# A change to a kernel

A Trainium2 kernel in Tile. Each change is traced through the code before it is run; then its result is given, and at the end why.

## The inputs

The reference program's inputs, by name, type and shape:

~~~text
x: float32 [3125, 64]
src: int32 [100000]
dst: int32 [100000]
edge_attr_64: float32 [100000, 64]
edge_type_8: int32 [100000]
edge_weight: float32 [100000]
L0_gnn_W0: float32 [64, 64]
L0_gnn_b0: float32 [64]
L0_gnn_a0: float32 [1, 128]
L0_gnn_ab0: float32 [1]
L0_gnn_W1: float32 [64, 64]
L0_gnn_b1: float32 [64]
L0_gnn_a1: float32 [1, 128]
L0_gnn_ab1: float32 [1]
L0_gnn_W2: float32 [64, 64]
L0_gnn_b2: float32 [64]
L0_gnn_a2: float32 [1, 128]
L0_gnn_ab2: float32 [1]
L1_gnn_u: float32 [16, 64]
L1_gnn_W1a: float32 [128, 128]
L1_gnn_b1a: float32 [128]
L1_gnn_W1b: float32 [128, 64]
L1_gnn_b1b: float32 [64]
L1_gnn_W2a: float32 [192, 128]
L1_gnn_b2a: float32 [128]
L1_gnn_W2b: float32 [128, 64]
L1_gnn_b2b: float32 [64]
L2_gnn_weight: float32 [8, 64, 64]
L2_gnn_self_loop_w: float32 [64, 64]
L3_gnn_W1p: float32 [128, 64]
L3_gnn_b1p: float32 [128]
L3_gnn_W1n: float32 [128, 64]
L3_gnn_b1n: float32 [128]
L3_gnn_W2p: float32 [64, 128]
L3_gnn_b2p: float32 [64]
L3_gnn_W2n: float32 [64, 128]
L3_gnn_b2n: float32 [64]
~~~

## The kernel

This version passes the check below. Parts that the changes do not touch are left out, as marked.

~~~python
from contextlib import ExitStack
import concourse.bass as bass
import concourse.tile as tile
from concourse import mybir
from concourse.bass import ds
from concourse.masks import make_identity
from concourse._compat import with_exitstack
F32 = mybir.dt.float32
BF = mybir.dt.bfloat16
F16 = mybir.dt.float16
I32 = mybir.dt.int32
U16 = mybir.dt.uint16
AF = mybir.ActivationFunctionType
OP = mybir.AluOpType
AX = mybir.AxisListType
PSUM = bass.MemoryType.PSUM
DRAM = bass.MemoryType.DRAM
N, D, E, R, H = 3125, 64, 100000, 8, 128
P = 128
T = 25
NP = T * P
EP, EC = 125, 800
W, NT = 8, 3
NW = (N + W - 1) // W
CAP = NT * P
G = 4
KEYS = T * W
BLK = 32
# ... lines 29 to 34 stand in the diff
DW = 64
NPAIR = NP * NP
NA = NPAIR + E
SPAN = 64
NQ1, NQ2 = 16, 2
SC1 = 450
# ... lines 41 to 46 stand in the diff
    return bass.IndirectOffsetOnAxis(ap=ap, axis=0)
def bc(a, *shape):
    return a.to_broadcast(list(shape))
def row_bc(v, n):
    return v.rearrange("(o f) -> o f", o=1).to_broadcast([P, n])
def col(v):
    return v.rearrange("(f o) -> f o", o=1)
def raise_flag(k, pool, x, p=P):
    nc = k.nc
    f = pool.tile([P, 1], F32, name="flg", tag="flg", bufs=2)
    nc.vector.tensor_reduce(f[:p], x, axis=AX.X, op=OP.max)
    nc.vector.tensor_tensor(k.flag[:p], k.flag[:p], f[:p], op=OP.max)
def pow2_scale(k, pool, pp, bound, name):
    nc = k.nc
    b = pool.tile([1, 1], F32, name=name + "_b")
    e = pool.tile([1, 1], I32, name=name + "_e")
    s = pool.tile([1, 2], I32, name=name + "_s")
    nc.vector.tensor_scalar(b, bound, 2.0**-60, 2.0**100, op0=OP.max, op1=OP.min)
    nc.vector.tensor_scalar(e, b.bitcast(I32), 0x7F800000, None, op0=OP.bitwise_and)
    nc.vector.tensor_scalar(s[:, 0:1], e, -1.0, float((254 + 13) << 23), op0=OP.mult, op1=OP.add)
    nc.vector.tensor_scalar(s[:, 1:2], e, float(13 << 23), None, op0=OP.subtract)
    ps = pp.tile([P, 512], F32, name="pt")
    nc.tensor.matmul(ps[:, :2], k.ones[0:1, :], s.bitcast(F32), start=True, stop=True)
    o = pool.tile([P, 2], F32, name=name)
    nc.vector.tensor_copy(o, ps[:, :2])
    return o
def all_max(k, pool, pp, x, name):
# ... lines 74 to 77 left out
    nc.vector.tensor_reduce(m, pt[:1, :P], axis=AX.X, op=OP.max)
    return m
def load_chunk(k, t, src, g, eng):
    nc = k.nc
    lo = g * GW
    n = min(GW, N - lo)
    full = n // P
    if full:
        eng.dma_start(t[:, :full, :], src[lo : lo + full * P, :].rearrange("(t p) f -> p t f", p=P))
    if n % P:
        nc.vector.memset(t[:, full, :], 0.0)
        eng.dma_start(t[: n % P, full, :], src[lo + full * P : lo + n, :])
def store_chunk(nc, dst, x, t0, n):
    lo = t0 * P
    m = min(n * P, N - lo)
    full = m // P
    if full:
        nc.sync.dma_start(dst[lo : lo + full * P, :].rearrange("(t p) f -> p t f", p=P), x[:, :full, :])
    if m % P:
        nc.sync.dma_start(dst[lo + full * P : lo + m, :], x[: m % P, full, :])
def transpose_chunk(k, pp, dst, src, nf, n):
    nc = k.nc
    for c0 in range(0, n, 4):
        c1 = min(n, c0 + 4)
        pt = pp.tile([P, 512], F32, name="pt")
        for j in range(c0, c1):
            nc.tensor.transpose(pt[:nf, (j - c0) * P : (j - c0 + 1) * P], src[:, j, :], k.ident)
        nc.scalar.copy(dst[:nf, c0 * P : c1 * P], pt[:nf, : (c1 - c0) * P])
def layer_norm(k, sp, x, y):
    nc = k.nc
    n = x.shape[1]
# ... lines 109 to 111 left out
    nc.vector.tensor_tensor(y, x, y, op=OP.add)
    nc.vector.tensor_reduce(m, y, axis=AX.X, op=OP.add)
    nc.vector.tensor_scalar(m, m, 1.0 / D, None, op0=OP.mult)
    nc.vector.tensor_tensor(y, y, bc(m.unsqueeze(2), P, n, D), op=OP.subtract)
    nc.scalar.activation(q, y, AF.Square)
    nc.vector.tensor_reduce(v, q, axis=AX.X, op=OP.add)
    nc.scalar.activation(v, v, AF.Sqrt, bias=k.eps, scale=1.0 / D)
    nc.vector.reciprocal(v, v)
    nc.vector.tensor_tensor(x, y, bc(v.unsqueeze(2), P, n, D), op=OP.mult)
def edge_slots(k, A, sp, pp):
    nc = k.nc
    XW = EC + CAP - BLK
    raw = {}
    for n, q in (("dst", nc.sync), ("src", nc.scalar), ("edge_type_8", nc.sync)):
        t = sp.tile([EP, XW], I32, name="raw_" + n)
        raw[n] = t
        nc.gpsimd.memset(t[96:EP, EC:], 4095 if n == "dst" else 0)
        q.dma_start(t[: EP - 1], view(A[n], 0, [[EC, EP - 1], [1, XW]]))
        q.dma_start(t[EP - 1 :, :EC], view(A[n], (EP - 1) * EC, [[EC, 1], [1, EC]]))
    dst, src, ty = raw["dst"], raw["src"], raw["edge_type_8"]
    nb = EC // BLK
    tau = sp.tile([EP, G * P], U16, name="tau")
    nc.vector.tensor_copy(tau, k.wrow[:EP])
    bf = sp.tile([EP, nb], F32, name="bf")
    bi = sp.tile([EP, nb], I32, name="bi")
    nc.vector.tensor_scalar(bi, dst[:, 0:EC:BLK], 3, None, op0=OP.logical_shift_right)
    nc.vector.tensor_copy(bf, bi)
    one = sp.tile([EP, 1], BF, name="one")
    nc.vector.memset(one, 1.0)
    ind = sp.tile([EP, nb, G * P], BF, name="ind")
    for j in range(nb):
        nc.vector.tensor_scalar(ind[:, j, :], tau, bf[:, j : j + 1], None, op0=OP.is_gt)
    pk = sp.tile([EP, XW], I32, name="pk")
    tb = sp.tile([EP, XW], I32, name="tb")
# ... lines 146 to 149 left out
    for q in range(5):
        (nc.sync, nc.scalar)[q % 2].dma_start(
            k.xt[q * 625 : (q + 1) * 625, :].rearrange("(p b) c -> p b c", b=nb),
            view(pk, q * 25 * pst, [[pst, 25], [BLK, nb], [1, CAP]]),
        )
    pc = pp.tile([P, 512], F32, name="pt")
    for g in range(G):
        for j in range(nb):
            nc.tensor.matmul(pc[:, g : g + 1], ind[:, j, g * P : (g + 1) * P], one, start=(j == 0), stop=(j == nb - 1))
    cnt = sp.tile([P, G], F32, name="blk")
    nc.vector.tensor_scalar(cnt, pc[:, :G], 1.0, 1.0, op0=OP.max, op1=OP.subtract)
    ci = sp.tile([P, G], I32, name="blki")
# ... lines 162 to 168 stand in the diff
        for g in range(G):
            nc.tensor.transpose(ps[:, g * P : (g + 1) * P], sl[:, g, b * P : (b + 1) * P].bitcast(F32), k.ident)
        nc.scalar.copy(xs[:, :, b].bitcast(F32), ps)
    F = G * P * NT
    xf = xs.rearrange("p w b -> p (w b)")
    t1 = sp.tile([P, F], I32, name="t1")
    t2 = sp.tile([P, F], I32, name="t2")
    t3 = sp.tile([P, F], I32, name="t3")
    inv = sp.tile([P, F], BF, name="inv")
    w3 = lambda a: a.rearrange("p (w b) -> p w b", b=NT)
    nc.vector.tensor_scalar(t3, xf, 127, None, op0=OP.bitwise_and)
    nc.scalar.copy(k.slf, t3)
# ... lines 181 to 184 left out
    nc.vector.tensor_tensor(w3(inv), w3(t2), bc(k.wrow.unsqueeze(2), P, G * P, NT), op=OP.not_equal)
    nc.vector.tensor_scalar(inv, inv, 255.0, None, op0=OP.mult)
    nc.vector.tensor_tensor(k.key, t1, inv, op=OP.max)
    nv = sp.tile([P, 1], F32, name="nv")
    nc.vector.tensor_reduce(nv, inv, axis=AX.X, op=OP.add)
    ps = pp.tile([P, 512], F32, name="pt")
    nc.tensor.matmul(ps[:, 0:1], k.ones128, nv, start=True, stop=True)
    nc.vector.tensor_scalar(nv, ps[:, 0:1], float(255 * (F * P - E)), None, op0=OP.not_equal)
    nc.vector.tensor_tensor(k.flag, k.flag, nv, op=OP.max)
    nc.vector.tensor_scalar(t2, xf, 16, 0x700, op0=OP.logical_shift_right, op1=OP.bitwise_and)
    t4 = sp.tile([P, F], U16, name="t4")
    nc.vector.tensor_scalar(t4, t2, 16256.0, None, op0=OP.add)
    for q, t in enumerate((k.slf, k.key, t4.bitcast(BF))):
        nc.scalar.dma_start(k.fields[q], t)
def slot_iotas(k, pool):
    nc = k.nc
    it = pool.tile([P, KEYS, 2], I32, name="it")
    k.ioa, k.iob = pool.tile([P, P, 2], BF, name="ioa"), pool.tile([P, KEYS, 2], BF, name="iob")
    nc.gpsimd.iota(it, pattern=[[1, KEYS], [0, 2]], base=0, channel_multiplier=0)
    nc.vector.tensor_copy(k.iob, it)
    nc.vector.tensor_copy(k.ioa, k.iob[:, :P, :])
def one_hots(k, ap, o, sl, key):
    nc = k.nc
    v = lambda t, n: bc(t[:, o : o + 6].rearrange("p (j u) -> p j u", u=2).unsqueeze(2), P, 3, n, 2)
    a = ap.tile([P, 3, P, 2], BF, name="oa")
    b = ap.tile([P, 3, KEYS, 2], BF, name="ob")
    nc.vector.tensor_tensor(a, v(sl, P), bc(k.ioa.unsqueeze(1), P, 3, P, 2), op=OP.is_equal)
    nc.vector.tensor_tensor(b, v(key, KEYS), bc(k.iob.unsqueeze(1), P, 3, KEYS, 2), op=OP.is_equal)
    return a, b, v
def window_products(k, ps, a, b):
    for t in range(6):
        k.nc.tensor.matmul(
            ps[:, t // 3].rearrange("p s d -> p (s d)"), a[:, t // 2, :, t % 2], b[:, t // 2, :, t % 2], start=(t % 3 == 0), stop=(t % 3 == 2)
        )
def pair_counts(k, C, ap, pp):
    nc = k.nc
    ng = (NW + 1) // 2
    for g in range(ng):
# ... lines 223 to 231 stand in the diff
    f = [a3.tile([P, G * P * NT], BF, name=f"fld{q}", bufs=1) for q in range(3)]
    for q in range(3):
        nc.scalar.dma_start(f[q], k.fields[q])
    slot_iotas(k, k.sidx)
    stage = None
    for g in range(ng):
        a, b, v = one_hots(k, ap, 6 * g, f[0], f[1])
        a4 = ap.tile([P, 3, P, 2], BF, name="oc")
        nc.vector.tensor_tensor(a4, a, v(f[2], P), op=OP.mult)
        ps = pp.tile([P, 2, T, W], F32, name="pc")
        window_products(k, ps, a4, b)
        gg = g % 8
        if gg == 0:
            stage = a3.tile([P, T, P], U16, name="stage")
        nc.scalar.copy(stage[:, :, 16 * gg : 16 * gg + 16].rearrange("p s (w d) -> p w s d", d=W), ps)
        if gg == 7 or g == ng - 1:
            if gg < 7:
                nc.vector.memset(stage[:, :, 16 * (gg + 1) :], 0)
            nc.sync.dma_start(k.td[g // 8], stage.rearrange("p s d -> p (s d)"))
        yield
def to_columns(k, sp, pp, v, pad, out):
    nc = k.nc
    nf = E // P
    nb = nf // P
# ... lines 256 to 262 stand in the diff
    nc.scalar.dma_start(t[rb : rb + 1, nb, :tl], v[nf * P :].rearrange("(r e) -> r e", r=1))
    f = t
    if not isf:
        f = sp.tile([P, nb + 1, P], F32, name="ec_f", bufs=2)
        nc.scalar.copy(f, t)
    for b0 in range(0, nb + 1, 4):
        w = min(4, nb + 1 - b0)
        ps = pp.tile([P, 512], F32, name="pt")
        for b in range(w):
            nc.tensor.transpose(ps[:, b * P : (b + 1) * P], f[:, b0 + b, :], k.ident)
        lo, hi = b0 * P, min(NTL, (b0 + w) * P)
        nc.scalar.copy(out[:, lo:hi], ps[:, : hi - lo])
def zero_chunk(i):
    return min(T - 1, ((i + 1) * N // NTL + 100) // P)
# ... lines 277 to 291 stand in the diff
    nc.vector.tensor_copy(k.w0, row)
    ps = pp.tile([P, 512], F32, name="pt")
    nc.tensor.matmul(ps[:, :NG], k.ones[0:1, :], row, start=True, stop=True)
# ... lines 295 to 314 stand in the diff
    nc.scalar.dma_start(k.dld, dl)
    nc.scalar.dma_start(k.wcd, wc.rearrange("p a b -> p (a b)"))
def pair_tables(k, A, sp, pp):
    nc = k.nc
    XW = EC + SPAN
    r = {}
    for n in ("src", "dst"):
        t = sp.tile([EP, XW], I32, name="pt_" + n)
        r[n] = t
        nc.gpsimd.memset(t[0:1, :SPAN], -1)
        nc.scalar.dma_start(t[0:1, SPAN:], view(A[n], 0, [[EC, 1], [1, EC]]))
        nc.scalar.dma_start(t[1:], view(A[n], EC - SPAN, [[EC, EP - 1], [1, XW]]))
    w = sp.tile([EP, EC], F32, name="pt_w")
    nc.scalar.dma_start(w, A["edge_weight"].rearrange("(p c) -> p c", p=EP))
    src, dst = r["src"], r["dst"]
    key = sp.tile([EP, XW], I32, name="pkey")
    k0 = sp.tile([EP, XW], U16, name="k0")
    k1 = sp.tile([EP, XW], U16, name="k1")
    nc.vector.tensor_scalar(key, dst, 15, 12, op0=OP.bitwise_and, op1=OP.logical_shift_left)
    nc.vector.tensor_tensor(key, key, src, op=OP.bitwise_or)
    nc.vector.tensor_scalar(key, key, 0xFFFF, None, op0=OP.bitwise_and)
    nc.vector.tensor_copy(k0, key)
    nc.vector.tensor_copy(k1[:, : XW - 1], k0[:, 1:])
    pr = pp.tile([EP, 2, 512], F32, name="pr", bufs=1)
    for d in range(1, SPAN + 1):
        eq = sp.tile([EP, EC], BF, name="eq", bufs=3)
        o = k0[:, SPAN - d : XW - d] if d % 2 == 0 else k1[:, SPAN - 1 - d : XW - 1 - d]
        nc.vector.tensor_tensor(eq, k0[:, SPAN:], o, op=OP.is_equal)
        for h in range(2):
            nc.tensor.matmul(pr[:, h, : EC // 2], k.identb[:EP, :EP], eq[:, h * 400 : (h + 1) * 400], start=(d == 1), stop=(d == SPAN))
    fl = sp.tile([EP, EC], F32, name="fl")
    nc.vector.tensor_tensor(fl, dst[:, SPAN:], dst[:, SPAN - 1 : XW - 1], op=OP.is_lt)
    raise_flag(k, sp, fl, EP)
    nc.vector.tensor_tensor(fl, dst[:, SPAN:], dst[:, :EC], op=OP.is_equal)
    raise_flag(k, sp, fl, EP)
    rec = sp.tile([EP, EC, 4], F32, name="rec_")
    rank = rec[:, :, 1]
# ... lines 352 to 358 stand in the diff
    nc.vector.scalar_tensor_tensor(rec[:, :, 0], sf, float(NP), df, op0=OP.mult, op1=OP.add)
    tri = sp.tile([EP, EC], I32, name="tri", tag="tri")
    trf = sp.tile([EP, EC], F32, name="trf")
    nc.gpsimd.iota(tri, pattern=[[1, EC]], base=NPAIR, channel_multiplier=EC)
# ... lines 363 to 374 stand in the diff
    nc.vector.tensor_scalar(m1, m1, 8.0, None, op0=OP.mult)
    sc = pow2_scale(k, sp, pp, m1, "wsc_")
    nc.vector.tensor_copy(k.wsc, sc)
    nc.scalar.activation(rec[:, :, 2], w, AF.Copy, scale=k.wsc[:EP, 0:1])
    t = sp.tile([EP, EC], I32, name="tri", tag="tri")
    s_, d_ = src[:, SPAN:], dst[:, SPAN:]
    parts = ((d_, OP.logical_shift_right, 7, P * NP), (s_, OP.bitwise_and, 127, NP), (s_, OP.logical_shift_right, 7, P), (d_, OP.bitwise_and, 127, 1))
    for a, (x, o0, c0, m) in enumerate(parts):
        nc.vector.tensor_scalar(t, x, c0, None, op0=o0)
        if a == 0:
            nc.vector.tensor_scalar(rec[:, :, 3], t, float(m), None, op0=OP.mult)
# ... lines 386 to 392 stand in the diff
        for q in range(0, nq, 8):
            m8 = sp.tile([EP, 8], F32, name="m8", bufs=2)
            nc.vector.max(m8, fl)
            n = min(8, nq - q)
# ... lines 397 to 418 stand in the diff
        av = sp.tile([P, step, 4], F16, name="av")
        nc.gpsimd.dma_start(ai[:, :n], k.aic[:, j0 : j0 + n])
        nc.gpsimd.dma_start(av[:, :n].rearrange("p c f -> p (c f)"), k.avc[:, 4 * j0 : 4 * (j0 + n)])
        for j in range(n):
            e = min(P, E - (j0 + j) * P)
            i = nc.gpsimd.indirect_dma_start(out=k.ad, out_offset=at(ai[:e, j : j + 1]), in_=av[:e, j, :], in_offset=None).ins
            z0 = k.zero_upto(zero_chunk(j0 + j - 1)) if k.scat else 0
            z1 = k.zero_upto(zero_chunk(j0 + j))
            tc.declare_no_dep(i, group="zero", keep=k.zeros[z0:z1], reason="its chunks are zero by then")
            if k.scat:
                tc.declare_no_dep(i, group="scat", reason="the pairs are distinct")
            tc.add_to_no_dep_group("scat", i)
            k.scat.append(i)
def shared_pairs(k, ap):
    nc, tc = k.nc, k.tc
    first = True
    for rk, nq in ((1, NQ1), (2, NQ2)):
        t = lambda n, s, d: ap.tile(s, d, name=f"{n}{rk}")
        pos, val = t("pos", [EP, nq], F32), t("val", [EP, nq], F32)
        ii, g = t("ii", [EP, nq], I32), t("g", [EP, nq, 4], F32)
        nc.vector.tensor_scalar(val, k.dpos[rk], 0.5, None, op0=OP.is_gt)
        nc.vector.tensor_scalar(pos, k.dpos[rk], 1.0, 0.0, op0=OP.subtract, op1=OP.max)
        nc.vector.tensor_scalar(ii, pos, k.base[:, 1:2], None, op0=OP.add)
        for c in range(nq):
            nc.gpsimd.indirect_dma_start(out=g[:, c, :], out_offset=None, in_=k.rec, in_offset=at(ii[:, c : c + 1]))
        if rk == 2:
            ti, tv, t2, tq = t("ti", [EP, nq], I32), t("tv", [EP, nq], U16), t("t2", [EP, nq], U16), t("tq", [EP, nq], F32)
            nc.vector.tensor_copy(ti, g[:, :, 3])
            tf = k.td.rearrange("b p (c o) -> (b p c) o", o=1)
            for c in range(nq):
                nc.gpsimd.indirect_dma_start(out=tv[:, c : c + 1], out_offset=None, in_=tf, in_offset=at(ti[:, c : c + 1]))
# ... lines 450 to 453 left out
        tri, trf, m, ix = t("tri", [EP, nq], I32), t("trf", [EP, nq], F32), t("m", [EP, nq], F32), t("ix", [EP, nq], I32)
        nc.gpsimd.iota(tri, pattern=[[1, nq]], base=NPAIR, channel_multiplier=EC)
        nc.vector.tensor_copy(trf, tri)
        nc.vector.tensor_tensor(m, g[:, :, 0], trf, op=OP.subtract)
        nc.vector.tensor_tensor(m, m, val, op=OP.mult)
        nc.vector.tensor_tensor(ix, m, trf, op=OP.add)
        a, b = t("a", [EP, nq, 4], F16), t("b", [EP, nq, 4], F16)
        for c in range(nq):
            i = nc.gpsimd.indirect_dma_start(out=a[:, c, :], out_offset=None, in_=k.ad, in_offset=at(ix[:, c : c + 1])).ins
            if first:
                for j in k.zeros + k.scat:
                    tc.add_manual_dep(i, j.name, mybir.DependencyInfo(mybir.DependencyClass.Sync, mybir.DependencyReason.DATA), reason="all pairs are written")
                first = False
        for s in range(2):
            q, y = t("q", [EP, nq], F32), t("y", [EP, nq], F32)
            nc.vector.tensor_tensor(q, a[:, :, 2 * s], a[:, :, 2 * s + 1], op=OP.add)
            nc.vector.tensor_scalar(y, g[:, :, 2], 1.0 - 2 * s, 0.0, op0=OP.mult, op1=OP.max)
            nc.vector.tensor_tensor(q, q, y, op=OP.add)
            nc.vector.tensor_copy(b[:, :, 2 * s], q)
            nc.vector.tensor_tensor(b[:, :, 2 * s + 1], q, b[:, :, 2 * s], op=OP.subtract)
        for c in range(nq):
            nc.gpsimd.indirect_dma_start(out=k.ad, out_offset=at(ix[:, c : c + 1]), in_=b[:, c, :], in_offset=None)
def gat_weights(k, pool, pp, A, l):
    nc = k.nc
    Wt, b, a, ab = (A[f"L0_gnn_{n}{l}"] for n in ("W", "b", "a", "ab"))
    wb = pool.tile([D, D + 1], F32, name="wb")
    av = pool.tile([D, D + 2], F32, name="gav")
# ... lines 481 to 483 left out
    nc.scalar.dma_start(av[:, D : D + 2], a.rearrange("o (s f) -> f (o s)", f=D))
    nc.scalar.dma_start(abt[D : D + 1, :], col(ab))
    nc.vector.tensor_copy(av[:, :D], k.ident[:D, :D])
    pw = pp.tile([P, 512], F32, name="pz")
    nc.tensor.matmul(pw[: D + 1, : D + 2], wb, av, start=True, stop=True)
    wa = pool.tile([D + 1, D + 2], F32, name=f"wa{l}")
    nc.vector.tensor_copy(wa, pw[: D + 1, : D + 2])
    nc.vector.tensor_tensor(wa[D : D + 1, D + 1 :], wa[D : D + 1, D + 1 :], abt[D : D + 1, :], op=OP.add)
    return wa
def project(k, sp, pp, wa, hc, g, Z, adr):
    nc = k.nc
    pz = pp.tile([P, 512], F32, name="pz")
    for c0 in range(0, GD, 2):
        c1 = min(GD, c0 + 2)
# ... lines 498 to 500 left out
        for j in range(c0, c1):
            nc.tensor.transpose(pt[:D, (j - c0) * P : (j - c0 + 1) * P], hc[:, j, :], k.ident)
        nc.scalar.copy(hT[:D, : (c1 - c0) * P], pt[:D, : (c1 - c0) * P])
        for j in range(c0, c1):
            nc.tensor.matmul(pz[:, j * 66 : (j + 1) * 66], hT[:, (j - c0) * P : (j - c0 + 1) * P], wa, start=True, stop=True)
    nc.scalar.copy(Z[:, g * GD : (g + 1) * GD, :], pz[:, : GD * 66].rearrange("p (t f) -> p t f", f=66))
    nc.sync.dma_start(adr[g : g + 1, :].rearrange("o (t p) -> p (o t)", p=P), Z[:, g * GD : (g + 1) * GD, D + 1])
def gat_layer(k, l, C, Z, adr, wp, sp, pa, pp, done):
# ... lines 509 to 511 left out
    nc.vector.tensor_reduce(mm[:, 0:1], Z[:, :, D], axis=AX.X, op=OP.max)
    nc.vector.tensor_reduce(mm[:, 1:2], Z[:, :, D], axis=AX.X, op=OP.min)
# ... lines 514 to 516 left out
    nc.vector.tensor_reduce(m1, pt[:2, :P], axis=AX.X, op=OP.max)
# ... lines 518 to 523 left out
    Ew, ks = t("Ew", [P, 2, T]), t("ks", [P, T])
    nc.scalar.activation(Ew[:, 0, :], Z[:, :, D], AF.Exp, bias=nM[:, 0:1])
    nc.scalar.activation(Ew[:, 1, :], Z[:, :, D], AF.Exp, bias=nM[:, 1:2], scale=0.01)
    nc.vector.tensor_scalar(ks, Z[:, :, D], STEEP, None, op0=OP.mult)
    x, u, F = t("tx", [P, T]), t("tu", [P, T]), t("F", [P, 2, T])
    nc.vector.tensor_scalar(x, Z[:, :, D + 1], M[:, 0:1], None, op0=OP.add)
    nc.vector.tensor_scalar(u, x, 0.01, None, op0=OP.mult)
    nc.vector.tensor_tensor(F[:, 0, :], x, u, op=OP.max)
    nc.vector.tensor_tensor(F[:, 1, :], u, F[:, 0, :], op=OP.subtract)
    nc.vector.tensor_tensor(F[:, 0, :], x, F[:, 0, :], op=OP.subtract)
    nc.scalar.activation(F, F, AF.Exp)
    nc.vector.tensor_scalar(M[:, 1:2], M[:, 1:2], M[:, 0:1], 80.0, op0=OP.add, op1=OP.is_gt)
    nc.vector.tensor_tensor(k.flag, k.flag, M[:, 1:2], op=OP.max)
    Gt = t("Gt", [P, T, 2, 196], BF)
    nc.vector.memset(Z[:, :, D], 1.0)
    if l == 0:
        nc.vector.memset(Gt[:, :, :, 195], 1.0)
    for c in range(0, T, GD):
        for b in range(2):
            f = sp.tile([P, GD, 65], F32, name="q", tag="q")
            g = Gt[:, c : c + GD, b, :195].rearrange("p t (c f) -> p t c f", f=65)
            nc.vector.tensor_tensor(f, Z[:, c : c + GD, :65], bc(Ew[:, b, c : c + GD].unsqueeze(2), P, GD, 65), op=OP.mult)
            nc.scalar.copy(g[:, :, 0, :], f)
            nc.vector.tensor_tensor(f, f, g[:, :, 0, :], op=OP.subtract)
            nc.scalar.copy(g[:, :, 1, :], f)
# ... lines 549 to 577 stand in the diff
        ivb = bc(iv.unsqueeze(2), P, GD, D)
        if l < 2:
            nc.vector.scalar_tensor_tensor(h, r[:, :, :D], 0.0, ivb, op0=OP.max, op1=OP.mult)
# ... lines 581 to 587 stand in the diff
        w1t = wp.tile([D + 1, H], F32, name="w1t")
        nc.sync.dma_start(w1t[:D, :], A["L1_gnn_W1a"][:D, :])
# ... lines 590 to 599 stand in the diff
                def done(g, h, l=l, Zn=Zn):
                    project(k, sp, pp, wa[l + 1], h, g, Zn, k.adr[l + 1])
            else:
                Zn = None
                def done(g, h):
                    xc = sp.tile([P, GD, D], F32, name="q", tag="q")
                    load_chunk(k, xc, A["x"], g, nc.sync)
                    m = sp.tile([P, GD], F32, name="ln_m", bufs=1)
                    v = sp.tile([P, GD], F32, name="ln_v", bufs=1)
                    q = sp.tile([P, GD, D], F32, name="r", tag="r", bufs=1)
                    nc.vector.tensor_tensor(h, xc, h, op=OP.add)
                    nc.vector.tensor_reduce(m, h, axis=AX.X, op=OP.add)
                    nc.vector.tensor_scalar(m, m, 1.0 / D, None, op0=OP.mult)
                    nc.vector.tensor_tensor(h, h, bc(m.unsqueeze(2), P, GD, D), op=OP.subtract)
                    nc.vector.tensor_tensor(q, h, h, op=OP.mult)
                    nc.vector.tensor_reduce(v, q, axis=AX.X, op=OP.add)
                    nc.scalar.activation(v, v, AF.Sqrt, bias=k.eps, scale=1.0 / D)
                    nc.vector.reciprocal(v, v)
                    nc.vector.tensor_tensor(h, h, bc(v.unsqueeze(2), P, GD, D), op=OP.mult)
                    nc.sync.dma_start(k.x1d[g * GW : (g + 1) * GW, :].rearrange("(t p) f -> p t f", p=P), h)
                    for c0 in range(0, GD, 2):
                        c1 = min(GD, c0 + 2)
# ... lines 622 to 624 left out
                        for j in range(c0, c1):
                            nc.tensor.transpose(pt[:D, (j - c0) * P : (j - c0 + 1) * P], h[:, j, :], k.ident)
                        nc.scalar.copy(hT[:D, : (c1 - c0) * P], pt[:D, : (c1 - c0) * P])
                        pz = pp.tile([P, 512], F32, name="pz")
                        for j in range(c0, c1):
                            nc.tensor.matmul(pz[:, (j - c0) * H : (j - c0 + 1) * H], hT[:, (j - c0) * P : (j - c0 + 1) * P], w1t, start=True, stop=True)
                        y = sp.tile([P, 2, H], F32, name="q", tag="q")
                        nc.scalar.copy(y[:, : c1 - c0], pz[:, : (c1 - c0) * H].rearrange("p (t f) -> p t f", f=H))
                        lo = g * GW + c0 * P
                        nc.sync.dma_start(k.t1[lo : lo + (c1 - c0) * P, :].rearrange("(t p) f -> p t f", p=P), y[:, : c1 - c0])
            gat_layer(k, l, C, Z, k.adr[l], wp, sp, pa, pp, done)
            Z = Zn
def edge_net(k, A, acc, accd, sp, pp, beside):
    nc, tc = k.nc, k.tc
    nc.vector.memset(acc, 0.0)
    nc.vector.memset(accd, 0.0)
    w1e = sp.tile([D, H], F32, name="w1e", bufs=1)
    dl = sp.tile([P, NG * UE], F32, name="dlr", bufs=1)
    wc = sp.tile([P, 2, NTL], F32, name="wcr", bufs=1)
    srcc = sp.tile([P, NTL], I32, name="srcc", bufs=1)
    nc.scalar.dma_start(srcc, k.srcd)
    nc.sync.dma_start(w1e, A["L1_gnn_W1a"][D:, :])
    nc.sync.dma_start(dl, k.dld)
    nc.sync.dma_start(wc.rearrange("p a b -> p (a b)"), k.wcd)
    adds = []
    for g in range(NG):
        n = min(UE, NTL - g * UE)
        lo = g * UE * P
        ne = min(n * P, E - lo)
        et = sp.tile([D, UE * P], F32, name="et")
        if ne < n * P:
            nc.vector.memset(et[:, ne : n * P], 0.0)
        nc.sync.dma_start(et[:, :ne], A["edge_attr_t"][:, lo : lo + ne])
        gs = sp.tile([P, UE, H], F32, name="gs", bufs=4)
        for u in range(n):
            nc.gpsimd.indirect_dma_start(out=gs[:, u, :], out_offset=None, in_=k.t1, in_offset=at(srcc[:, g * UE + u : g * UE + u + 1]))
        oh = sp.tile([P, UE, DW], F32, name="oh")
        nc.vector.tensor_tensor(oh[:, :n], bc(dl[:, g * UE : g * UE + n].unsqueeze(2), P, n, DW), bc(k.iof.unsqueeze(1), P, n, DW), op=OP.is_equal)
        po = pp.tile([P, DW], F32, name="po")
        pd = pp.tile([2, DW], F32, name="pd", bufs=1)
        for u in range(n):
            nc.tensor.matmul(pd, wc[:, :, g * UE + u], oh[:, u, :], start=(u == 0), stop=(u == n - 1))
        for c in range(0, n, 4):
            w = min(4, n - c)
            ps = pp.tile([P, 4, H], F32, name="ph")
# ... lines 670 to 678 left out
        if g < 4:
            w0 = load()
        else:
            with tc.issue_after(adds[g - 4]):
                w0 = load()
        a, d = acc[:, ds(w0, DW)], accd[:, ds(w0, DW)]
        nc.vector.tensor_tensor(d, d, pd, op=OP.add)
        adds.append(nc.vector.tensor_tensor(a, a, po, op=OP.add).ins)
# ... lines 687 to 690 left out
def inv_degrees(k, deg, sp, pp):
    nc = k.nc
    ps = pp.tile([P, T, 2], F32, name="ph", tag="ph")
# ... lines 694 to 702 left out
    nc.vector.tensor_tensor(k.dv, d, m, op=OP.mult)
# ... lines 704 to 760 left out
def node_net(k, acc, x, Ys, x2T, sp, pp):
# ... lines 762 to 764 left out
    nc.vector.tensor_scalar(inv, k.cnt, 1.0, None, op0=OP.max)
    nc.vector.reciprocal(inv, inv)
    nc.vector.tensor_scalar(has, k.cnt, 0.0, None, op0=OP.is_gt)
    for g in range(NCH):
        t0 = g * GD
        xc = x[:, t0 : t0 + GD, :]
        b3 = lambda a: bc(a[:, t0 : t0 + GD].unsqueeze(2), P, GD, D)
        ps = pp.tile([P, 512], F32, name="pz")
# ... lines 773 to 777 left out
        nc.vector.tensor_tensor(hb, bc(k.b1b.unsqueeze(1), P, GD, D), b3(has), op=OP.mult)
# ... lines 779 to 783 left out
        for c0, c1 in ((0, 512), (512, GW)):
# ... lines 785 to 787 left out
        ps = pp.tile([P, 512], F32, name="pz")
# ... lines 789 to 795 left out
            py = pp.tile([P, 512], F32, name="py")
# ... lines 797 to 801 left out
def rel_conv(k, x, Ys, x2T, sp, pp):
    nc = k.nc
    for c in range(0, T, 4):
# ... lines 805 to 808 left out
        ps = pp.tile([P, 512], F32, name="pr")
# ... lines 810 to 829 left out
def signed_convs(k, x, out, wp, sp, pa, pp):
    nc = k.nc
    CW = 1536
    adm = k.ad[:NPAIR, :].rearrange("(s p d) f -> s p d f", p=P, d=NP)
# ... lines 834 to 838 left out
    def conv(tb, sc, finish):
# ... lines 840 to 843 left out
        for d0 in range(0, NP, CW):
            w = min(CW, NP - d0)
            nch = (w + 511) // 512
            acc = [[pa.tile([P, 512], F32, name=f"ac{c}{s}") for s in range(2)] for c in range(nch)]
            for s in range(T):
                a = sp.tile([P, CW, 4], F16, name="at", bufs=6)
                (nc.sync, nc.scalar)[s % 2].dma_start(a[:, :w], adm[s, :, d0 : d0 + w, :])
                for c in range(nch):
                    cw = min(512, w - c * 512)
                    for sg in range(2):
                        for hl in range(2):
                            nc.tensor.matmul(acc[c][sg][:, :cw], Y[:, s, sg, :], a[:, c * 512 : c * 512 + cw, 2 * sg + hl], start=(s == 0 and hl == 0), stop=(s == T - 1 and hl == 1))
            for c in range(nch):
# ... lines 857 to 859 left out
                for sg in range(2):
                    ag = sp.tile([P, 512], F32, name=f"ag{sg}")
                    nc.scalar.copy(ag[:, :cw], acc[c][sg][:, :cw])
# ... lines 863 to 865 left out
                nc.vector.tensor_tensor(b[:, :n], po[:, :n], tb[:, t0 : t0 + n], op=OP.add)
# ... lines 867 to 879 left out
    def first(t0, n, b):
# ... lines 881 to 885 left out
        nc.scalar.activation(hT[:, : n * P], ph[:, : n * P], AF.Relu, bias=k.sb1)
        py = pp.tile([P, 4, 2, D], F32, name="po")
# ... lines 888 to 891 left out
    conv(tb1, sc1, first)
    mx = wp.tile([P, 2], F32, name="smx")
    flat = tb2.rearrange("p t s f -> p (t s f)")
    nc.vector.tensor_reduce(mx[:, 0:1], flat, axis=AX.X, op=OP.max)
    nc.vector.tensor_reduce(mx[:, 1:2], flat, axis=AX.X, op=OP.min)
# ... lines 897 to 901 left out
    def second(t0, n, b):
        y = sp.tile([P, 4, D], F32, name="sy")[:, :n]
        nc.vector.tensor_tensor(y, b[:, :n, 0, :], b[:, :n, 1, :], op=OP.subtract)
        nc.vector.tensor_tensor(y, y, bc(k.sb2.unsqueeze(1), P, n, D), op=OP.add)
# ... lines 906 to 910 left out
def gnn_kernel(ctx, tc, A, out):
    nc = tc.nc
    k = Ctx()
    k.nc, k.tc = nc, tc
    k.scat = []
    cp = ctx.enter_context(tc.tile_pool(name="cp", bufs=1))
    dp = ctx.enter_context(tc.tile_pool(name="dp", bufs=1, space=DRAM))
    c = lambda n, s, d=F32: cp.tile(s, d, name=n)
    dd = lambda n, s, d=F32: dp.tile(s, d, name=n)
    k.ad, k.rec = dd("ad", [NA, 4], F16), dd("rec", [E, 4])
    k.xt, k.fields = dd("xt", [E // BLK, CAP], I32), dd("fields", [3, P, G * P * NT], BF)
    k.td = dd("td", [T, P, T * P], U16)
    k.aid, k.aic, k.avc = dd("aid", [E]), dd("aic", [P, NTL], I32), dd("avc", [P, NTL * 4], F16)
    k.srcd = dd("srcd", [P, NTL], I32)
    k.dld, k.wcd = dd("dld", [P, NG * UE]), dd("wcd", [P, 2 * NTL])
# ... lines 926 to 972 stand in the diff
            Ys = l1.tile([P, T, R, P], F16, name="Ys")
            x2T = l1.tile([D, NP], F32, name="x2T")
            with tc.tile_pool(name="l2", bufs=1) as l2:
                acc = l2.tile([P, NP + DW], F32, name="acc")
                accd = l2.tile([2, NP + DW], F32, name="accd")
                with tc.tile_pool(name="n0", bufs=3) as sp, tc.tile_pool(name="n1", bufs=2, space=PSUM) as pp:
                    with tc.tile_pool(name="t0", bufs=3) as ap, tc.tile_pool(name="t2", bufs=2) as a3, tc.tile_pool(name="t1", bufs=2, space=PSUM) as tp:
                        k.sidx = l2
                        edge_net(k, A, acc, accd, sp, pp, relation_counts(k, ap, a3, tp))
                    nc.sync.dma_start(x, k.x1d.rearrange("(t p) f -> p t f", p=P))
                    inv_degrees(k, accd, sp, pp)
                with tc.tile_pool(name="w0", bufs=1) as sp, tc.tile_pool(name="w1", bufs=2, space=PSUM) as pp:
                    later_weights(k, A, lp, sp, pp)
                with tc.tile_pool(name="q0", bufs=2) as sp, tc.tile_pool(name="q1", bufs=2, space=PSUM) as pp:
                    node_net(k, acc, x, Ys, x2T, sp, pp)
            with tc.tile_pool(name="s0", bufs=2, side=other) as sp:
                scatter_pairs(k, sp, SC1, NTL)
                with tc.tile_pool(name="s1", bufs=1, side=other) as ap:
                    shared_pairs(k, ap)
            with tc.tile_pool(name="r0", bufs=2) as sp, tc.tile_pool(name="r1", bufs=2, space=PSUM) as pp:
                rel_conv(k, x, Ys, x2T, sp, pp)
        with tc.tile_pool(name="c0", bufs=1) as wp, tc.tile_pool(name="c1", bufs=2) as sp, tc.tile_pool(name="ca", bufs=1, space=PSUM) as pa, tc.tile_pool(name="cq", bufs=1, space=PSUM) as pp:
            signed_convs(k, x, out, wp, sp, pa, pp)
_OUTS = [((N, D), "float32")]
def kernel(**inputs):
# ... lines 998 to 1004 left out
    def put(name, a):
        a = _np.ascontiguousarray(a)
        arrays[f"in_{name}_dram"] = a
        args[name] = nc.dram_tensor(f"in_{name}_dram", a.shape, _mybir.dt.from_np(a.dtype), kind="ExternalInput").ap()
    for name, v in inputs.items():
        put(name, v)
    put("edge_attr_t", _np.asarray(inputs["edge_attr_64"]).T)
    o = nc.dram_tensor("out_0_dram", (N, D), F32, kind="ExternalOutput").ap()
# ... lines 1013 to 1016 left out
~~~

## The check

Each version is built for the chip and then run in the instruction-level simulator with its race detector on. The run must end, and the outputs must be finite and agree with the reference within bounds. A version can fail by a data race, a semaphore race, a deadlock, NaN or inf, wrong values, a read of memory that it has not written, or a refusal by the build. The simulator fills memory that was never written with NaN and refuses most reads of bytes that still belong to an earlier tile. Tile gives a tile its slot at its first write; tiles of one tag take their slots in the order in which the code first writes them, while other ready work may be reordered; a deadlock over slots is found when the kernel is built.

## Change 1, to the kernel above

~~~diff
--- before.py
+++ after.py
@@ -29,6 +29,8 @@
 GD = 5
 GW = GD * P
 NCH = T // GD
+CN = -(-N // 64) * 64
+CW = [min(GW, CN - g * GW) for g in range(NCH)]
 NTL = (E + P - 1) // P
 UE = 8
 NG = (NTL + UE - 1) // UE
@@ -41,6 +43,29 @@
 STEEP = 2.0**60
 class Ctx:
     pass
+class Arena:
+    def __init__(self, flat):
+        self.flat, self.at, self.slots = flat, 0, {}
+    def tile(self, shape, dtype, name=None, tag=None, bufs=1):
+        tag = tag or name
+        size = mybir.dt.size(dtype)
+        for d in shape[1:]:
+            size *= d
+        if tag not in self.slots:
+            room = -(-size // 64) * 64
+            self.slots[tag] = [[self.at + i * room for i in range(bufs)], 0, room]
+            self.at += bufs * room
+            assert self.at <= 2 * self.flat.shape[1], (name, self.at, self.flat.shape)
+        offs, n, room = self.slots[tag]
+        assert size <= room, (name, size, room)
+        self.slots[tag][1] = n + 1
+        o = offs[n % len(offs)]
+        ap = self.flat[: shape[0], o // 2 : (o + size) // 2].bitcast(dtype)
+        if len(shape) == 3:
+            ap = ap.rearrange("p (a b) -> p a b", b=shape[2])
+        elif len(shape) == 4:
+            ap = ap.rearrange("p (a b c) -> p a b c", b=shape[2], c=shape[3])
+        return ap
 def view(ap, off, dims):
     return bass.AP(tensor=ap.tensor, offset=ap.offset + off, ap=dims)
 def at(ap):
@@ -162,7 +187,7 @@
     nc.vector.tensor_copy(ci, cnt)
     sl = sp.tile([P, G, CAP], I32, name="sl")
     for g in range(G):
-        nc.gpsimd.indirect_dma_start(out=sl[:, g, :], out_offset=None, in_=k.xt, in_offset=at(ci[:, g : g + 1]))
+        k.slots_read = nc.gpsimd.indirect_dma_start(out=sl[:, g, :], out_offset=None, in_=k.xt, in_offset=at(ci[:, g : g + 1])).ins
     xs = sp.tile([P, G * P, NT], I32, name="xs")
     for b in range(NT):
         ps = pp.tile([P, 512], F32, name="pt")
@@ -223,9 +248,10 @@
         a, b, _ = one_hots(k, ap, 6 * g, k.slf, k.key)
         ps = pp.tile([P, 2, T, W], F32, name="pc")
         window_products(k, ps, a, b)
-        nc.scalar.copy(C[:, :, 2 * W * g : 2 * W * (g + 1)].rearrange("p s (w d) -> p w s d", d=W), ps)
-    if 2 * W * ng < NP:
-        nc.vector.memset(C[:, :, 2 * W * ng :], 0.0)
+        h, o = divmod(2 * W * g, GW)
+        nc.scalar.copy(C[h][:, :, o : o + 2 * W].rearrange("p s (w d) -> p w s d", d=W), ps)
+    if 2 * W * ng < CN:
+        nc.vector.memset(C[-1][:, :, 2 * W * ng - (NCH - 1) * GW :], 0.0)
 def relation_counts(k, ap, a3, pp):
     nc = k.nc
     ng = (NW + 1) // 2
@@ -256,7 +282,7 @@
     rb = nf - nb * P
     tl = E - nf * P
     isf = v.dtype == F32
-    t = sp.tile([P, nb + 1, P], v.dtype, name="ec_f" if isf else "ec_i", bufs=2)
+    t = sp.tile([P, nb + 1, P], v.dtype, name="ec_f" if isf else "ec_i", bufs=2 if isf else 1)
     nc.gpsimd.memset(t[:, nb, :], pad)
     nc.scalar.dma_start(t[:, :nb, :], v[: nb * P * P].rearrange("(b r e) -> r b e", b=nb, r=P))
     nc.scalar.dma_start(t[:rb, nb, :], v[nb * P * P : nf * P].rearrange("(r e) -> r e", e=P))
@@ -277,15 +303,21 @@
 def edge_columns(k, A, sp, pp):
     nc = k.nc
     tl = E - (E // P) * P
-    dl = sp.tile([P, NG * UE], F32, name="dl")
+    dl = sp.tile([P, NG * UE], F32, name="dl", tag="trf")
     nc.vector.memset(dl[:, NTL:], 4095.0)
     wc = sp.tile([P, 2, NTL], F32, name="wc")
-    srcc = sp.tile([P, NTL], I32, name="srcc_")
+    srcc = sp.tile([P, NTL], I32, name="srcc_", tag="pt_src")
     to_columns(k, sp, pp, A["src"], 0, srcc)
     to_columns(k, sp, pp, A["dst"], 4095, dl)
     to_columns(k, sp, pp, A["edge_weight"], 0.0, wc[:, 0, :])
-    bad = sp.tile([P, NTL], F32, name="bad")
-    nc.vector.tensor_tensor(bad, dl[:, :NTL], k.lim[:, :NTL], op=OP.is_gt)
+    lim = sp.tile([P, NTL], F32, name="wabs", tag="df")
+    c0 = 0
+    for i in range(1, NTL + 1):
+        if i == NTL or k.limc[i] != k.limc[c0]:
+            nc.gpsimd.memset(lim[:, c0:i], k.limc[c0])
+            c0 = i
+    bad = sp.tile([P, NTL], F32, name="bad", tag="fl")
+    nc.vector.tensor_tensor(bad, dl[:, :NTL], lim, op=OP.is_gt)
     raise_flag(k, sp, bad[:, : NTL - 1])
     row = sp.tile([1, NG], F32, name="row")
     nc.vector.tensor_copy(row, dl[0:1, 0:NTL:UE])
@@ -295,20 +327,20 @@
     v = dl.rearrange("p (g u) -> p g u", u=UE)
     nc.vector.tensor_tensor(v, v, bc(ps[:, :NG].unsqueeze(2), P, NG, UE), op=OP.subtract)
     for lim, op in ((DW - 0.5, OP.is_gt), (-0.5, OP.is_lt)):
-        bad = sp.tile([P, NTL], F32, name="bad")
+        bad = sp.tile([P, NTL], F32, name="bad", tag="fl")
         nc.vector.tensor_scalar(bad, dl[:, :NTL], lim, None, op0=op)
         raise_flag(k, sp, bad[:, : NTL - 1])
         raise_flag(k, sp, bad[:tl, NTL - 1 :], tl)
     nc.vector.tensor_scalar(wc[:, 1, :], wc[:, 0, :], -1.0, 0.0, op0=OP.mult, op1=OP.max)
     nc.vector.tensor_scalar(wc[:, 0, :], wc[:, 0, :], 0.0, None, op0=OP.max)
-    av = sp.tile([P, NTL, 4], F16, name="av_")
+    av = sp.tile([P, NTL, 4], F16, name="av_", tag="rec_")
     for s in range(2):
-        wa = sp.tile([P, NTL], F32, name="wabs")
+        wa = sp.tile([P, NTL], F32, name="wabs", tag="df")
         nc.scalar.activation(wa, wc[:, s, :], AF.Copy, scale=k.wsc[:, 0:1])
         nc.scalar.copy(av[:, :, 2 * s], wa)
         nc.vector.tensor_tensor(av[:, :, 2 * s + 1], wa, av[:, :, 2 * s], op=OP.subtract)
     nc.scalar.dma_start(k.avc, av.rearrange("p c f -> p (c f)"))
-    aic = sp.tile([P, NTL], I32, name="aic_")
+    aic = sp.tile([P, NTL], I32, name="aic_", tag="pt_dst")
     to_columns(k, sp, pp, k.aid, 0.0, aic)
     nc.scalar.dma_start(k.aic, aic)
     nc.scalar.dma_start(k.srcd, srcc)
@@ -352,7 +384,7 @@
     nc.scalar.copy(rank.rearrange("p (h c) -> p h c", h=2), pr[:, :, : EC // 2])
     nc.vector.tensor_scalar(fl, rank, 2.5, None, op0=OP.is_gt)
     raise_flag(k, sp, fl, EP)
-    sf = sp.tile([EP, EC], F32, name="sf")
+    sf = sp.tile([EP, EC], F32, name="sf", tag="pkey")
     df = sp.tile([EP, EC], F32, name="df")
     nc.scalar.copy(sf, src[:, SPAN:])
     nc.scalar.copy(df, dst[:, SPAN:])
@@ -363,12 +395,12 @@
     nc.scalar.copy(trf, tri)
     nc.gpsimd.tensor_tensor(fl, rec[:, :, 0], trf, op=OP.subtract)
     nc.vector.scalar_tensor_tensor(fl, rank, 0.0, fl, op0=OP.is_equal, op1=OP.mult)
-    ai = sp.tile([EP, EC], F32, name="ai_")
+    ai = sp.tile([EP, EC], F32, name="ai_", tag="df")
     nc.vector.tensor_tensor(ai, fl, trf, op=OP.add)
     nc.scalar.dma_start(k.aid.rearrange("(p c) -> p c", p=EP), ai)
     mx = sp.tile([P, 1], F32, name="wmx")
     nc.vector.memset(mx, 0.0)
-    wa = sp.tile([EP, EC], F32, name="wabs")
+    wa = sp.tile([EP, EC], F32, name="wabs", tag="df")
     nc.scalar.activation(wa, w, AF.Abs)
     nc.vector.tensor_reduce(mx[:EP], wa, axis=AX.X, op=OP.max)
     m1 = all_max(k, sp, pp, mx, "wm1")
@@ -386,7 +418,7 @@
         else:
             nc.vector.scalar_tensor_tensor(rec[:, :, 3], t, float(m), rec[:, :, 3], op0=OP.mult, op1=OP.add)
     nc.scalar.dma_start(k.rec.rearrange("(p c) f -> p c f", p=EP), rec)
-    io = sp.tile([EP, EC], F32, name="io")
+    io = sp.tile([EP, EC], F32, name="io", tag="pkey")
     nc.vector.tensor_scalar(io, trf, k.base[:, 0:1], None, op0=OP.subtract)
     for rk, nq in ((1, NQ1), (2, NQ2)):
         nc.vector.scalar_tensor_tensor(fl, rank, float(rk), io, op0=OP.is_equal, op1=OP.mult)
@@ -397,22 +429,23 @@
             nc.vector.tensor_copy(k.dpos[rk][:, q : q + n], m8[:, :n])
             nc.vector.scalar_tensor_tensor(fl, fl, m8[:, n - 1 : n], fl, op0=OP.is_lt, op1=OP.mult)
         raise_flag(k, sp, fl, EP)
-def zero_pairs(k, z):
+def zero_pairs(k, after):
     nc, tc = k.nc, k.tc
-    nc.gpsimd.memset(z, 0.0)
-    q = z.shape[1]
-    own = k.ad[NPAIR:, :].rearrange("(p c) f -> p (c f)", p=EP)
-    put = [nc.sync.dma_start(own[:, i : i + q], z[:EP]).ins for i in range(0, EC * 4, q)]
+    own = k.ad[NPAIR:, :].rearrange("(p r c) f -> p r (c f)", p=EP, c=100)
+    put = [nc.sync.dma_start(own, bc(k.zt[:EP, :400].unsqueeze(1), EP, EC // 100, 400)).ins]
+    tc.add_manual_dep(put[0], after.name, mybir.DependencyInfo(mybir.DependencyClass.Sync, mybir.DependencyReason.DATA), reason="the slots come first")
+    adm = k.ad[:NPAIR, :].rearrange("(s p d) f -> p s (d f)", p=P, d=NP)
     for c in range(T):
-        put.append(nc.sync.dma_start(k.ad[:NPAIR, :].rearrange("(s p d) f -> p s d f", p=P, d=NP)[:, :, c * P : (c + 1) * P, :], bc(z[:, : P * 4].rearrange("p (d f) -> p d f", f=4).unsqueeze(1), P, T, P, 4)).ins)
+        lo = c * P * 4
+        for h0, h1 in ((0, 13), (13, T)):
+            put.append(nc.sync.dma_start(adm[:, h0:h1, lo : lo + P * 4], bc(k.zt.unsqueeze(1), P, h1 - h0, P * 4)).ins)
     for i in put:
         tc.add_to_no_dep_group("zero", i)
-    n = len(put) - T
     k.zeros = put
-    k.zero_upto = lambda c: n + c + 1
+    k.zero_upto = lambda c: 1 + 2 * (c + 1)
 def scatter_pairs(k, sp, c0, c1):
     nc, tc = k.nc, k.tc
-    step = 100
+    step = 80
     for j0 in range(c0, c1, step):
         n = min(step, c1 - j0)
         ai = sp.tile([P, step], I32, name="ai")
@@ -549,29 +582,34 @@
             nc.vector.tensor_tensor(g[:, :, 2, :], f, g[:, :, 1, :], op=OP.subtract)
     n = 196 if l == 0 else 195
     for g in range(NCH):
+        w = CW[g]
         ad = sp.tile([P, GW], F32, name="ad")
         nc.sync.dma_start(ad, bc(adr[g : g + 1, :], P, GW))
         acc = [pa.tile([P, 2, 196], F32, name=f"acc{j}") for j in range(GD)]
         for s in range(T):
-            Cs = C[:, s, g * GW : (g + 1) * GW]
-            ib = sp.tile([P, GW], BF, name="ib")
-            cb = sp.tile([P, GW], BF, name="cb")
-            nc.scalar.activation(ib, ad, AF.Sigmoid, bias=ks[:, s : s + 1], scale=STEEP)
+            Cs = C[g][:, s, :]
+            ib = sp.tile([P, GW], BF, name="ib", bufs=4)[:, :w]
+            cb = sp.tile([P, GW], BF, name="cb", bufs=3)[:, :w]
+            nc.scalar.activation(ib, ad[:, :w], AF.Sigmoid, bias=ks[:, s : s + 1], scale=STEEP)
             nc.vector.tensor_tensor(ib, ib, Cs, op=OP.mult)
             nc.vector.tensor_tensor(cb, Cs, ib, op=OP.subtract)
             for j in range(GD):
+                m = min(P, w - j * P)
                 for b, y in ((0, ib), (1, cb)):
-                    nc.tensor.matmul(acc[j][:, b, :n], y[:, j * P : (j + 1) * P], Gt[:, s, b, :n], start=(s == 0 and b == 0), stop=(s == T - 1 and b == 1))
-        h = sp.tile([P, GD, D], F32, name="h")
+                    nc.tensor.matmul(acc[j][:m, b, :n], y[:, j * P : j * P + m], Gt[:, s, b, :n], start=(s == 0 and b == 0), stop=(s == T - 1 and b == 1))
+        h = sp.tile([P, GD, D], F32, name="h", bufs=1)
         r = sp.tile([P, GD, 65], F32, name="r", bufs=1)
         for j in range(GD):
             d = g * GD + j
+            m = min(P, w - j * P)
             q = sp.tile([P, 2, 195], F32, name="q", tag="q")
+            if m < P:
+                nc.vector.memset(r[m:, j], 0.0)
             if l == 0:
-                nc.vector.tensor_reduce(k.cnt[:, d : d + 1], acc[j][:, :, 195], axis=AX.X, op=OP.add)
+                nc.vector.tensor_reduce(k.cnt[:m, d : d + 1], acc[j][:m, :, 195], axis=AX.X, op=OP.add)
             for b in range(2):
-                nc.scalar.activation(q[:, b], acc[j][:, b, :195], AF.Copy, scale=F[:, b, d : d + 1])
-            nc.vector.tensor_reduce(r[:, j], q.rearrange("p b (c f) -> p f b c", f=65), axis=AX.XY, op=OP.add)
+                nc.scalar.activation(q[:m, b], acc[j][:m, b, :195], AF.Copy, scale=F[:m, b, d : d + 1])
+            nc.vector.tensor_reduce(r[:m, j], q[:m].rearrange("p b (c f) -> p f b c", f=65), axis=AX.XY, op=OP.add)
         iv = sp.tile([P, GD], F32, name="iv")
         nc.vector.scalar_tensor_tensor(iv, r[:, :, 64], 0.0, r[:, :, 64], op0=OP.is_equal, op1=OP.add)
         nc.vector.reciprocal(iv, iv)
@@ -581,7 +619,7 @@
         else:
             nc.vector.tensor_tensor(h, r[:, :, :D], ivb, op=OP.mult)
         done(g, h)
-def attention(k, A, C):
+def attention(k, A, C, st):
     nc, tc = k.nc, k.tc
     with tc.tile_pool(name="gw", bufs=1) as wp, tc.tile_pool(name="gs", bufs=2) as sp, tc.tile_pool(name="ga", bufs=1, space=PSUM) as pa, tc.tile_pool(name="gp", bufs=1, space=PSUM) as pp:
         wa = [gat_weights(k, wp, pp, A, l) for l in range(3)]
@@ -590,10 +628,10 @@
         nc.sync.dma_start(w1t[D : D + 1, :], A["L1_gnn_b1a"].rearrange("(o f) -> o f", o=1))
         Z = wp.tile([P, T, 66], F32, name="Z")
         for g in range(NCH):
-            xc = sp.tile([P, GD, D], F32, name="h")
+            xc = sp.tile([P, GD, D], F32, name="h", bufs=1)
             load_chunk(k, xc, A["x"], g, nc.sync)
             project(k, sp, pp, wa[0], xc, g, Z, k.adr[0])
-        scatter_pairs(k, sp, 0, SC1)
+        scatter_pairs(k, st, 0, SC1)
         for l in range(3):
             if l < 2:
                 Zn = wp.tile([P, T, 66], F32, name="Z")
@@ -926,47 +964,45 @@
     k.adr = [dd(f"adr{l}", [NCH, GW]) for l in range(3)]
     k.x1d, k.t1 = dd("x1d", [NP, D]), dd("t1", [NP, H])
     k.ident, k.ones, k.eps, k.flag = c("ident", [P, P]), c("ones", [2, P]), c("eps", [P, 1]), c("flag", [P, 1])
+    k.w0, k.cnt, k.dv = c("w0", [1, NG], I32), c("cnt", [P, T]), c("dv", [P, 2, T])
     make_identity(nc, k.ident)
     nc.vector.memset(k.ones, 1.0)
     nc.vector.memset(k.eps, 1e-5)
     nc.vector.memset(k.flag, 0.0)
-    k.w0, k.cnt, k.dv = c("w0", [1, NG], I32), c("cnt", [P, T]), c("dv", [P, 2, T])
+    nc.vector.memset(k.cnt, 0.0)
     k.dpos = {1: c("dpos1", [EP, NQ1]), 2: c("dpos2", [EP, NQ2])}
     k.wsc, k.base, k.iof = c("wsc", [P, 2]), c("base", [EP, 2]), c("iof", [P, DW])
     other = "left" if tc.default_side == "right" else "right"
-    with ExitStack() as fs:
-        fp = fs.enter_context(tc.tile_pool(name="f0", bufs=1, side=other))
-        k.slf, k.key = fp.tile([P, G * P * NT], BF, name="slf"), fp.tile([P, G * P * NT], BF, name="key")
-        with tc.tile_pool(name="e0", bufs=1) as sp, tc.tile_pool(name="e1", bufs=2, space=PSUM) as pp:
+    k.zt = c("zt", [P, 4 * P], F16)
+    nc.gpsimd.memset(k.zt, 0.0)
+    k.limc = [((zero_chunk(i) + 1) * P - 0.5) for i in range(NTL)]
+    with tc.tile_pool(name="cc", bufs=1) as cc, tc.tile_pool(name="st", bufs=2, side=other) as st:
+        call = cc.tile([P, T * CN], BF, name="C")
+        C = [call[:, T * g * GW : T * (g * GW + CW[g])].rearrange("p (s d) -> p s d", s=T) for g in range(NCH)]
+        cut = 44832
+        with tc.tile_pool(name="f0", bufs=1, side=other) as fp, tc.tile_pool(name="e1", bufs=2, space=PSUM) as pp:
+            k.slf, k.key = fp.tile([P, G * P * NT], BF, name="slf"), fp.tile([P, G * P * NT], BF, name="key")
+            sp = Arena(call[:, :cut])
             k.wrow = sp.tile([P, G * P], I32, name="wrow")
-            k.identb = sp.tile([P, P], BF, name="identb")
+            k.identb = cp.tile([P, P], BF, name="identb")
             k.ones128 = sp.tile([P, P], F32, name="ones128")
-            slot_iotas(k, fp)
             bi = sp.tile([EP, 2], I32, name="bi2")
             nc.gpsimd.iota(k.wrow, pattern=[[1, G * P]], base=0, channel_multiplier=0)
+            slot_iotas(k, fp)
             nc.gpsimd.iota(bi[:, 0:1], pattern=[[0, 1]], base=NPAIR - 1, channel_multiplier=EC)
             nc.gpsimd.iota(bi[:, 1:2], pattern=[[0, 1]], base=0, channel_multiplier=EC)
             nc.vector.tensor_copy(k.iof, k.iob[:, :DW, 0])
             nc.vector.tensor_copy(k.base, bi)
             nc.vector.tensor_copy(k.identb, k.ident)
             nc.vector.memset(k.ones128, 1.0)
-            k.lim = sp.tile([P, NTL], F32, name="lim")
-            c0 = 0
-            for i in range(1, NTL + 1):
-                if i == NTL or zero_chunk(i) != zero_chunk(c0):
-                    nc.gpsimd.memset(k.lim[:, c0:i], (zero_chunk(c0) + 1) * P - 0.5)
-                    c0 = i
             edge_slots(k, A, sp, pp)
-            zt = fp.tile([P, 640], F16, name="zt")
-            zero_pairs(k, zt)
+            sp = Arena(call[:, cut:])
+            zero_pairs(k, k.slots_read)
             pair_tables(k, A, sp, pp)
             edge_columns(k, A, sp, pp)
-        with tc.tile_pool(name="cc", bufs=1) as cc:
-            C = cc.tile([P, T, NP], BF, name="C")
-            with tc.tile_pool(name="b0", bufs=3) as ap, tc.tile_pool(name="b1", bufs=3, space=PSUM) as pp:
-                pair_counts(k, C, ap, pp)
-            fs.close()
-            attention(k, A, C)
+            with tc.tile_pool(name="b0", bufs=3) as ap, tc.tile_pool(name="b1", bufs=3, space=PSUM) as p3:
+                pair_counts(k, C, ap, p3)
+        attention(k, A, C, st)
     with tc.tile_pool(name="l0", bufs=1) as lp:
         x = lp.tile([P, T, D], F32, name="x")
         with tc.tile_pool(name="l1", bufs=1) as l1:
~~~

### Trace

**1. Hunks in order.**
- Constants: CN and the module list CW. `Arena` is new and carves views out of one bf16 tile.
- edge_slots: keeps the last gather as `k.slots_read`.
- pair_counts: C becomes a list of five views.
- to_columns: `ec_i` goes to bufs=1.
- edge_columns and pair_tables: tags alias (trf, pt_src, pt_dst, df, fl, rec_, pkey); the limits are built locally.
- zero_pairs: source `k.zt`, 51 DMAs, a manual dep, a new `zero_upto`. scatter_pairs: step 80.
- gat_layer: width w per chunk, m rows per block; bufs of ib, cb and h change.
- attention: takes pool st.
- gnn_kernel: pools rearranged, arenas inside `call`, `k.cnt` zeroed, identb and zt in cp.

**2. Constants and C.** CN = 49*64 = 3136, CW = [640, 640, 640, 640, 576]. `call` holds 25*3136 = 78400 bf16 = 156800 bytes. `C[4]` covers 64000 to 64000+25*576 = 78400, the exact end. signed_convs assigns its own local `CW = 1536` before use, so the module name does not leak in.

**3. First arena: does it fit?** cut = 44832 elements = 89664 bytes, a multiple of 64. Allocations:
- wrow 2048, ones128 512, bi2 64: 2624.
- Three raw tiles of 1152 int32: 13824, sum 16448.
- tau 1024, bf 128, bi 128, one 64: 17792.
- ind 25600: 43392. pk and tb 9216: 52608. blk and blki 128: 52736.
- sl and xs 12288: 65024. t1, t2, t3 18432: 83456. inv 3072, nv 64, t4 3072: 89664.

The sum equals the limit and the assert is `<=`. Lines 146-149 and 181-184 are not printed; the exact match suggests that they allocate nothing.

**4. Second arena.** 67136 bytes are available.
- pt_src and pt_dst 6912, pt_w 3200, pkey 3456, k0 and k1 3456, eq 4800, fl 3200, flg 128, rec_ 12800, df 3200, tri 3200, trf 3200: 47552.
- wmx 64, wm1 64, pow2 tiles 256, m8 128: 48064.
- wc 6272, ec_i 3584, ec_f 7168, row 448: 65536.

That leaves 1600 spare. Aliases against their rooms: dl 3136 in 3200, srcc and aic 3128 in 3456, av 6256 in 12800, io and sf 3200 in 3456, lim and wabs 3128 in 3200. Every `assert size <= room` holds.

**5. Does an alias overwrite something still needed?** In code order:
- key is last read by `tensor_copy(k0, key)`, before sf; sf is last read by `rec[:, :, 0]`, before io.
- df is last read there too, before ai; ai's DMA to `k.aid` comes before wabs.
- trf is last read making io, before dl. src and dst are last read by the parts loop, before srcc and aic.
- rec is last read by the DMA to `k.rec`, before av.
- lim is read by the first `bad` before wabs rewrites df; the name lim is rebound by the for loop only after that read.

All are write-after-read inside one tile, which Tile's access history orders. The same covers pair_counts writing C over arena bytes.

**6. Hand-built view of pk.** `view(pk, q * 25 * pst, [[pst, 25], [BLK, nb], [1, CAP]])` now has a row of 39200 int32 rather than 1152. The Trainium skill's SBUF page says that dim 0 of a compute engine's operand must step exactly one row; this view is the source of a DMA. A separate name instead of XW fits a stride read from the AP, but this stays open. The free extent is 24*32+384 = 1152, inside the tile.

**7. Bitcasts.** Offsets are multiples of 64 and the row of 78400 bf16 is even, so 4-byte views are aligned.

**8. pair_counts.** ng = 196. g=0: h=0, o=0. g=39: o=624, ending at 640. g=40: h=1, o=0. g=195: divmod(3120, 640) = (4, 560), ending at 576. No write straddles, and 196*16 = 3136 fills CN, so skipping the memset leaves no hole. PSUM: e1 holds pt*2 plus pr at two banks, b1 holds three, 7 of 8.

**9. zero_pairs.** own is [125, 8, 400] and the source is zt[:125, :400]. adm is [128, 25, 12800]; chunk c covers 512 elements over rows 0-13 and 13-25. The list is 1 + 2T; `zero_upto(0)` = 3 covers own plus both halves of chunk 0, and `zero_upto(24)` = 51. The first scatter keeps from 0; later ones keep the new part, relying on earlier waits on the same issuing queue. At the second call, z0 continues from column 449. Is the manual dep a cycle? put[0] waits for the gather, the gather waits for the xt stores, and none of those waits for a put. It closes.

**10. gat_layer tail.** g=4: w=576, and at j=4, m=64. The matmul lhsT is y[:, 512:576] and the output acc[4][:64]. `start` at s=0, b=0 clears the bank's bits on quadrants 0 and 1, so b=1 then overwrites, and only [:m] is read. Are rows 64-127 of r[:, 4] unwritten? `nc.vector.memset(r[m:, j], 0.0)` writes them, starting at partition 64; iv becomes 1 and h is 0. `k.cnt[64:, 24]` is not written by the reduce; `nc.vector.memset(k.cnt, 0.0)` covers it, after `k.cnt` is created.

**11. bufs=1 on h.** Each h is written, consumed by done, then the next g writes. xc of the first loop shares the tag and finishes in project before the next. The r tag alternates r and q in code order as before. No circular wait appears.

**12. Names moved.** identb is allocated in cp before pair_tables. `slot_iotas(k, fp)` precedes the use of `k.iob` for iof. zt is memset before zero_pairs. limc is built before edge_columns.

**13. SBUF in attention.** Changes: C -3200, scatter tiles about -512, ib +2560, cb +1280, h -1280, zt and identb +1280: about +128 bytes. The total looks near the limit of about 208 KiB and cannot be formed, because lines 498-500 and 509-523 are left out.

**14. Weighing.** No printed line shows a fault. The riskiest new access is the arena bytes becoming C while DMAs still read them; one tile with tracked overlaps closes it. What remains is the unseen stride pst and the tight space in attention, which would surface as a build refusal. The forecast is a pass.

Verdict before the run: it passes the check (chance of passing: 70 in 100).

### Result

The version passed the check.

## Why change 1 passed

A near version read memory that it had not written, or went out of bounds:

~~~text
RuntimeError: Attempt to read data for sbuf tensor cnt_88 (id: 11) accessed memory that's partially uninitialized
~~~

From that version to this one:

~~~diff
--- before.py
+++ after.py
@@ -965,9 +965,10 @@
     k.x1d, k.t1 = dd("x1d", [NP, D]), dd("t1", [NP, H])
     k.ident, k.ones, k.eps, k.flag = c("ident", [P, P]), c("ones", [2, P]), c("eps", [P, 1]), c("flag", [P, 1])
+    k.w0, k.cnt, k.dv = c("w0", [1, NG], I32), c("cnt", [P, T]), c("dv", [P, 2, T])
     make_identity(nc, k.ident)
     nc.vector.memset(k.ones, 1.0)
     nc.vector.memset(k.eps, 1e-5)
     nc.vector.memset(k.flag, 0.0)
-    k.w0, k.cnt, k.dv = c("w0", [1, NG], I32), c("cnt", [P, T]), c("dv", [P, 2, T])
+    nc.vector.memset(k.cnt, 0.0)
     k.dpos = {1: c("dpos1", [EP, NQ1]), 2: c("dpos2", [EP, NQ2])}
     k.wsc, k.base, k.iof = c("wsc", [P, 2]), c("base", [EP, 2]), c("iof", [P, DW])
@@ -999,5 +1000,5 @@
             zero_pairs(k, k.slots_read)
             pair_tables(k, A, sp, pp)
-            edge_columns(k, A, sp, pp); print(sp.at)
+            edge_columns(k, A, sp, pp)
             with tc.tile_pool(name="b0", bufs=3) as ap, tc.tile_pool(name="b1", bufs=3, space=PSUM) as p3:
                 pair_counts(k, C, ap, p3)
~~~

Chunk 4 now has `CW[4]` = 576 columns, so at j=4 `m = min(P, w - j * P)` is 64. The changed reduce writes `k.cnt[:m, d : d + 1]`, which for d = 24 leaves partitions 64 to 127 of the last column of `cnt` unwritten. Before the change the reduce wrote all 128 rows of all 25 columns, so no fill was needed.

`node_net` reads the whole tile: `tensor_scalar(inv, k.cnt, 1.0, None, op0=OP.max)`, and again for `has`. The line that keeps this right is `nc.vector.memset(k.cnt, 0.0)`, with the creation of `k.cnt` moved above it.

The near version lacked that memset and stopped on `sbuf tensor cnt_88` being "partially uninitialized". The message names the tensor but not the reading instruction; that is likely the first read in `node_net`. Besides the moved creation line, the only other difference is a `print(sp.at)` at build time, which writes no memory.

The sibling hole in `r` is filled by `nc.vector.memset(r[m:, j], 0.0)`; no run without that line is shown. The deciding rule comes from the check and the message: a version can fail by a read of memory that it has not written, as here with the unwritten part of `cnt`.

On a chip. No chip run of this version is shown, and a pass in the simulator leaves that open.

The trace in hindsight. The forecast was right. Step 10 decided it: it derived m=64, named `k.cnt[64:, 24]` as unwritten by the reduce, and closed it with the memset. Step 14 nevertheless named the arena bytes as the riskiest access.

Step 5 is false where it says "rec is last read by the DMA to `k.rec`": `rank` is a view of rec and is read later, in the loop over `rk`; that is still before av.

Steps 3 and 6 leaned on left-out lines. The pass settles, for the simulator, the 89664-byte arena, the stride `pst` and the space in attention.

To carry over. When a loop's last block is cut to fewer partitions, list every tile that the block used to fill and every later read of the whole tile, and find the line that writes the dropped rows.
